# A change to a kernel

A Trainium2 kernel in raw Bass. Each change is traced through the code before it is run; then its result is given, and at the end why.

## The inputs

From the reference program:

~~~python
kernel_name = 'mk_xattn_ffn_d2_seqx_r8_9555c8'
~~~

The reference program's inputs, by name, type and shape:

~~~text
x: float32 [16, 128, 128]
ctx_1024: float32 [16, 77, 128]
L0_ffn_Wq: float32 [4, 128, 128]
L0_ffn_bq: float32 [4, 128]
L0_ffn_Wk: float32 [4, 128, 128]
L0_ffn_bk: float32 [4, 128]
L0_ffn_Wv: float32 [4, 128, 128]
L0_ffn_bv: float32 [4, 128]
L0_ffn_Wg1: float32 [128, 128]
L0_ffn_bg1: float32 [128]
L0_ffn_Wg2: float32 [128, 4]
L0_ffn_bg2: float32 [4]
L0_ffn_Wo: float32 [128, 128]
L0_ffn_bo: float32 [128]
L1_xattn_Wq: float32 [128, 128]
L1_xattn_Wk: float32 [128, 128]
L1_xattn_Wv: float32 [128, 128]
L1_xattn_Wo: float32 [128, 128]
L1_ffn_Wq: float32 [16, 128, 8]
L1_ffn_Wk: float32 [16, 128, 8]
L1_ffn_Wv: float32 [16, 128, 8]
L1_ffn_gate_W: float32 [128, 8]
L1_ffn_W1: float32 [8, 128, 512]
L1_ffn_b1: float32 [8, 512]
L1_ffn_W2: float32 [8, 512, 128]
L1_ffn_b2: float32 [8, 128]
L1_ffn_ln1_g: float32 [128]
L1_ffn_ln1_b: float32 [128]
L1_ffn_ln2_g: float32 [128]
L1_ffn_ln2_b: float32 [128]
~~~

## The kernel

This version passes the check below. Parts that the changes do not touch are left out, as marked.

~~~python
from contextlib import ExitStack
import numpy as np
import concourse.bass as bass
from concourse import mybir
F32 = mybir.dt.float32
F16 = mybir.dt.float16
ALU = mybir.AluOpType
ACT = mybir.ActivationFunctionType
X_AXIS = mybir.AxisListType.X
B, T, D, NKC = 16, 128, 128, 77
NH, HD = 16, 8
E0, E1, FF = 4, 8, 512
GROUP = 4
NS = 2
LANES = 2 * NS
SPS = GROUP // NS
W = SPS * T
NG = B // GROUP
CH = FF // 128
UNITS = E1 * CH
NQ = 4
NT = NH // NQ
VW = HD + 1
EPS = 1e-5
KEYS = {"B": T, "C": NKC, "D": T}
SCALE = {"B": HD ** -0.5, "C": HD ** -0.5, "D": D ** -0.5}
MASKED = -60000.0
PACK = (("ident", 128), ("w0", E0 * 3 * D), ("wg1", D), ("wo0", D), ("wq", D), ("wqp", D), ("wk", D), ("wkp", D),
        ("wv", D), ("wo1", D), ("dq", D), ("dk", D), ("dv", D), ("wg2", E0), ("gate", E1), ("bg1", 1),
        ("b0", 3 * E0), ("b1", UNITS), ("cos", T), ("sin", T), ("triL0", SPS * E0 * E0), ("triU0", SPS * E0 * E0),
        ("triL1", SPS * E1 * E1), ("triU1", SPS * E1 * E1))
PACK_AT, PACK_W = {}, 0
for _n, _w in PACK:
    PACK_AT[_n] = (PACK_W, PACK_W + _w)
    PACK_W += _w
ROWS = (("g1", D), ("b1", D), ("g2", D), ("b2", D), ("bg2", E0))
ROWS_AT, ROWS_W = {}, 0
for _n, _w in ROWS:
    ROWS_AT[_n] = (ROWS_W, ROWS_W + _w)
    ROWS_W += _w
HALF = (("ident16", 128), ("maskS", NT * T), ("maskST", NT * T), ("ones", NT * W), ("zeros", NT * W))
HALF_AT, HALF_W = {}, 0
for _n, _w in HALF:
    HALF_AT[_n] = (HALF_W, HALF_W + _w)
    HALF_W += _w
HOPS = (("ctxT", "A.xT", "A.s", "A.pT", "A.o", "B.xT", "B.hid", "B.lg", "B.qk", "B.v", "B.mt", "C.k", "C.v",
         "B.pv", "B.oT", "B.wo"),
        ("C.xT", "C.q", "C.mt", "C.pv", "C.oT", "C.wo",
         "D.xT", "D.qk", "D.v", "D.mt", "D.pv", "D.yT", "D.lg", "D.cT"))
NORMS = (("A", "B"), ("C", "D", "D2"))
LAYERS = (("B",), ("C", "D"))
UPP = SPS * NQ
LOW_DVE = (1, 3, 5)
BANKS, RING = 2, 4
STACK_DMAS = 3 * NT + 1
MAX_DMAS = NT
def way(half):
    def hop(t, name):
        return t, ("hop", name)
    def units(kind, t, L):
        return [(t + n * PITCH, (kind, L, n)) for n in range(UPP)]
    def exps(t, L):
        return (units("E", t, L) + units("PV", t + LAG, L)
                + [(t + PITCH * (n + 1) + 0.6, ("low", L, n)) for n in range(UPP)])
    def norm(t, n):
        return [(t, ("ln1", n)), (t + 2, ("ln2", n))]
    if half == 0:
        return ([(-4, ("load",)), hop(0, "ctxT")] + norm(0, "A")
                + [hop(3, "A.xT"), hop(4.5, "A.s"), hop(7, "A.pT"), hop(8.5, "A.o")] + norm(10, "B")
                + [hop(13, "B.xT"), hop(14.5, "B.hid"), hop(16, "B.lg"), hop(23, "B.qk"), (25, ("stack", "B")),
                   hop(26, "B.v")] + units("M", 37, "B") + [hop(46, "B.mt"), hop(48, "C.k"), hop(50, "C.v")]
                + exps(53, "B") + [hop(66, "B.pv"), hop(67.5, "B.oT"), hop(69, "B.wo")])
    return (norm(0, "C") + [hop(3, "C.xT"), hop(4.5, "C.q"), (8, ("stack", "C"))] + units("M", 19, "C")
            + [hop(28, "C.mt")] + exps(34, "C") + [hop(47, "C.pv"), hop(48.5, "C.oT"), hop(50, "C.wo")]
            + norm(51.5, "D") + [hop(54.5, "D.xT"), hop(56, "D.qk"), (58, ("stack", "D")), hop(59, "D.v")]
            + units("M", 70, "D") + [hop(79, "D.mt")] + exps(85, "D") + [hop(98, "D.pv")] + norm(99.5, "D2")
            + [(102.5, ("y",)), hop(104, "D.yT"), hop(105.5, "D.lg"), hop(109, "D.cT")])
def schedule():
    due = []
    for lane in range(LANES):
        for t, st in way(lane // NS):
            t += START[lane]
            due.append((t % PERIOD, lane // NS + int(t // PERIOD), (st[0], lane) + st[1:]))
    t = MOE_START
    due.append((t, 2, ("moe_start",)))
    for n in range(UNITS):
        due.append((t + (MOE_END - t) * (n + 0.5) / UNITS, 2, ("moe", n)))
    due.append((MOE_END, 2, ("moe_end",)))
    due.sort(key=lambda d: d[0])
    return [d[1:] for d in due]
PERIOD = 115.0
START = (7.0, 19.0, 0.0, 12.0)
PITCH = 1.0
LAG = 3.5
MOE_START, MOE_END = 8.5, 102.0
STEPS = schedule()
def numbers():
    counts = {"bank": 0, "E": 0, "low dve": 0, "low pool": 0}
    table = [{} for _ in range(NG)]
    for it in range(NG + 2):
        before = dict(counts)
        for age, st in STEPS:
            if 0 <= it - age < NG and st[0] in ("M", "E", "low"):
                kinds = {"M": ("bank",), "E": ("bank", "E"),
                         "low": ("low dve" if st[-1] in LOW_DVE else "low pool",)}[st[0]]
                for kind in kinds:
                    table[it - age][(kind,) + st] = counts[kind]
                    counts[kind] += 1
        if it == 2:
            per = {kind: counts[kind] - before[kind] for kind in counts}
    return table, per
NUMBERS, PER_ITERATION = numbers()
N_CONST = 7
LINKS = 102
def build(nc, x, ctx, pack, rows, half, w1, w2, b2, bo, out):
    with ExitStack() as stack:
        def sb(name, shape, dt=F32):
            return stack.enter_context(nc.sbuf_tensor(name, shape, dt))
        def sem(name):
            return stack.enter_context(nc.semaphore(name))
        def per_lane(make, name, *a):
            return [make(f"{name}{s}", *a) for s in range(LANES)]
        def first(make, name, *a):
            return [make(f"{name}{s}", *a) for s in range(NS)] + [None] * NS
        def second(make, name, *a):
            return [None] * NS + [make(f"{name}{s}", *a) for s in range(NS, LANES)]
# ... lines 127 to 136 left out
        neghalf = sb("neghalf", [128, GROUP])
        def P(name, rows_=128):
            a, b = PACK_AT[name]
            return pk[0:rows_, a:b]
        def R(name):
            a, b = ROWS_AT[name]
            return rw[:, a:b]
        def H(name):
            a, b = HALF_AT[name]
            return hf[:, a:b]
# ... lines 147 to 163 left out
        hid = first(sb, "hid", [128, SPS])
        hidw = first(sb, "hidw", [128, SPS, 128])
        lg = per_lane(sb, "lg", [128, SPS * E1])
# ... lines 167 to 182 left out
        hl = per_lane(sb, "hl", [128, 4, W], F16)
        hlC = first(sb, "hlC", [128, 4, W], F16)
        qk = per_lane(sb, "qk", [128, 2, NT, W], F16)
# ... lines 186 to 193 left out
        on = per_lane(sb, "on", [128, SPS, D])
        oT = per_lane(sb, "oT", [128, W])
# ... lines 196 to 202 left out
        yT = second(sb, "yT", [128, W])
        combT = second(sb, "combT", [E1, W])
        ring = RING * NT * T
        def in_ring(view):
            return view.rearrange("p (r w) -> p r w", r=RING)
# ... lines 208 to 223 left out
        bk = [stack.enter_context(nc.psum_tensor(f"bk{i}", [128, NT * T], F32)) for i in range(BANKS)]
        mb = [stack.enter_context(nc.psum_tensor(f"mb{i}", [128, 512], F32)) for i in range(LANES)]
        ub = stack.enter_context(nc.psum_tensor("ub", [128, GROUP * T], F32))
        db = stack.enter_context(nc.psum_tensor("db", [128, GROUP * D], F32))
        s_const = sem("s_const")
        s_w1hi, s_w1lo = sem("s_w1hi"), sem("s_w1lo")
        s_init_dve, s_init_pool = sem("s_init_dve"), sem("s_init_pool")
        s_ones = sem("s_ones")
        s_loaded = first(sem, "s_loaded")
        s_hop = per_lane(sem, "s_hop")
        s_read = per_lane(sem, "s_read")
        s_ve = per_lane(sem, "s_ve")
        s_rstd = per_lane(sem, "s_rstd")
        s_xn = per_lane(sem, "s_xn")
        s_nmA = first(sem, "s_nmA")
        s_hidw = first(sem, "s_hidw")
        s_lsub = per_lane(sem, "s_lsub")
        s_lexp = per_lane(sem, "s_lexp")
        s_wc = first(sem, "s_wc")
        s_qkf = first(sem, "s_qkf")
        s_hi = per_lane(sem, "s_hi")
        s_hl = per_lane(sem, "s_hl")
        s_stack = per_lane(sem, "s_stack")
        s_vhi = per_lane(sem, "s_vhi")
        s_m8 = per_lane(sem, "s_m8")
        s_max = per_lane(sem, "s_max")
        s_on = per_lane(sem, "s_on")
        s_xnb = second(sem, "s_xnb")
        s_y = second(sem, "s_y")
        s_base = second(sem, "s_base")
        s_comb = second(sem, "s_comb")
        s_full = [sem(f"s_full{i}") for i in range(BANKS)]
        s_free = [sem(f"s_free{i}") for i in range(BANKS)]
# ... lines 257 to 265 left out
        c_pool, c_poolF = sem("c_pool"), sem("c_poolF")
        def after(eng, s, value):
            if not (isinstance(value, int) and value <= 0):
                eng.wait_ge(s, value)
        def turn(lists, g, name):
            items = next(l for l in lists if name in l)
            return g * len(items) + items.index(name) + 1
        def hop(g, name):
            return turn(HOPS, g, name)
        def read(g, name):
            return hop(g, name) + 1
        def layer(g, L):
            return turn(LAYERS, g, L)
        def norm(g, N):
            return turn(NORMS, g, N)
        def values(s, L):
            return (vhiC[s % NS], vloC[s % NS]) if L == "C" else (vhi[s], vlo[s])
        def value_heads(t):
            return t[:, :, :, 0:HD].rearrange("p i h e -> p (i h) e")
        def bank_heads(bank, L):
            return bank[0:KEYS[L], 0:W].rearrange("p (n e) -> p n e", e=HD)
        def exp_unit(count, s, L, u):
            unit = ("E", s, L, u)
            return count("E", unit, RING)[0], count("E", unit)[1]
        def low_part(eng, count, st, done):
            _, s, L, u = st
            p, n = exp_unit(count, s, L, u)
            eng.wait_ge(s_exp, n + 1)
            nk = KEYS[L]
            eng.tensor_tensor(plo[0:nk, p, :], probs[0:nk, p, :], phi[0:nk, p, :], ALU.subtract
                              ).then_inc(done, 1)
        def run(eng, step, begin=None):
            def once(it):
                if begin:
                    begin(it)
                for age, st in STEPS:
                    if isinstance(it, int) and not 0 <= it - age < NG:
                        continue
                    def count(kind, unit, ring=1):
                        if isinstance(it, int):
                            n = NUMBERS[it - age][(kind,) + unit]
                            return n % ring, n // ring
                        n, per = NUMBERS[2 - age][(kind,) + unit], PER_ITERATION[kind]
                        assert NUMBERS[3 - age][(kind,) + unit] == n + per and per % ring == 0
                        return n % ring, it * (per // ring) + (n // ring - 2 * (per // ring))
                    step(it - age if age else it, count, st)
            for it in (0, 1):
                once(it)
            with eng.Fori(2, NG) as it:
                once(it)
            for it in (NG, NG + 1):
                once(it)
        block = stack.enter_context(nc.Block())
        @block.sync
        def _(sp):
            for dst, src in ((pk, pack), (hf, half), (w1f, w1), (w2f, w2), (b2f, b2), (bof, bo)):
                sp.dma_start(dst[:], src).then_inc(s_const, 16)
            sp.dma_start(rw[:], rows.partition_broadcast(128)).then_inc(s_const, 16)
            sp.wait_ge(s_const, N_CONST * 16)
            for s in range(LANES):
                sp.dma_start(qk[s][3:128:4, 1, :, :], H("ones")[0:32].rearrange("p (t w) -> p t w", t=NT)
                             ).then_inc(s_ones, 16)
            def step(g, count, st):
                kind = st[0]
                if kind == "load":
                    s = st[1]
                    after(sp, s_read[s], read(g - 1, "A.o"))
                    sp.sem_inc(s_passed[1], 1)
                    b0 = g * GROUP + s * SPS
                    sp.dma_start(xin[s][:], x[bass.ds(b0, SPS)].rearrange("b t d -> t b d")
                                 ).then_inc(s_loaded[s], 16)
                    sp.dma_start(cin[s][:], ctx[bass.ds(b0, SPS)].rearrange("b t d -> t b d")
                                 ).then_inc(s_loaded[s], 16)
                elif kind == "stack":
                    _, s, L = st
                    sp.wait_ge(s_hl[s], layer(g, L))
                    src = hlC[s - NS] if L == "C" else hl[s]
                    for t in range(NT):
                        rows_ = slice(32 * t, 32 * t + 32)
                        for r, pick in enumerate((src[rows_, 0:4:2, :], src[rows_, 0:4:3, :], src[rows_, 1:3, :])):
                            sp.dma_start(qk[s][r:128:4, :, t, :], pick).then_inc(s_stack[s], 16)
                    sp.dma_start(qk[s][3:128:4, 0, :, :], H("zeros")[0:32].rearrange("p (t w) -> p t w", t=NT)
                                 ).then_inc(s_stack[s], 16)
                elif kind == "hop" and st[2].endswith("mt"):
                    _, s, h = st
                    sp.wait_ge(s_read[s], read(g, h))
                    for t in range(NT):
                        sp.dma_start(qk[s][3:128:4, 0, t, :], mT[s][32 * t:32 * t + 32, :]
                                     ).then_inc(s_max[s], 16)
                elif kind == "moe_end":
                    sp.wait_ge(s_outb, g + 2)
                    sp.sem_inc(s_passed[1], 1)
                    sp.dma_start(out[bass.ds(g * GROUP, GROUP)].rearrange("b t d -> t b d"), outb[:]
                                 ).then_inc(s_store, 16)
            run(sp, step)
            sp.wait_ge(s_store, 1 + 16 * NG)
        @block.tensor
        def _(pe):
            mm = pe.matmul
            ident, ident16 = P("ident"), H("ident16")
            def hop_step(g, s, h):
                bank = mb[s]
                pe.wait_ge(s_read[s], hop(g, h))
                if h == "ctxT":
                    pe.wait_ge(s_loaded[s], 32 * (g + 1))
                    for i in range(SPS):
                        last = pe.transpose(bank[:, i * NKC:(i + 1) * NKC], cin[s][:, i, :], P("ident", NKC)[:, 0:NKC])
                elif h in ("A.xT", "B.xT", "C.xT", "D.xT"):
                    N = h[0]
                    pe.wait_ge(s_xn[s], norm(g, N))
                    src = xnD[s] if N == "D" else xn[s]
                    for i in range(SPS):
# ... lines 378 to 420 left out
                elif h.endswith("mt"):
                    pe.wait_ge(s_m8[s], layer(g, h[0]) * SPS)
                    half_bank = bank[:].bitcast(F16)
                    for i in range(SPS):
                        last = pe.transpose(half_bank[:, i * T:(i + 1) * T],
                                            m8[s][:, i, :, :].rearrange("p h e -> p (h e)"), ident16)
                elif h.endswith("oT"):
                    pe.wait_ge(s_on[s], layer(g, h[0]))
                    for i in range(SPS):
                        last = pe.transpose(bank[:, i * T:(i + 1) * T], on[s][:, i, :], ident)
# ... lines 431 to 445 left out
                    pe.wait_ge(s_comb[s], g + 1)
                    for i in range(SPS):
                        last = pe.transpose(bank[0:E1, i * T:(i + 1) * T], comb[:, (s - NS) * SPS + i, :], ident)
                last.then_inc(s_hop[s], 1)
            def stack_rows(s, n, q, t, i, width):
                return qk[s][32 * q:32 * q + 32, n, t, i * T:i * T + width]
            def weighted(g, count, s, L, u):
                i, q = divmod(u, NQ)
                if u == 0:
                    pe.wait_ge(s_read[s], hop(g, L + ".pv"))
                    if L == "C":
                        pe.wait_ge(s_read[s - NS], read(g, "C.v"))
                p, n = exp_unit(count, s, L, u)
                pe.wait_ge(s_exp, n + 1)
                if u in LOW_DVE:
                    pe.wait_ge(s_lodve, count("low dve", ("low", s, L, u))[1] + 1)
                else:
                    pe.wait_ge(s_lopool, count("low pool", ("low", s, L, u))[1] + 1)
                nk = KEYS[L]
                v_hi, v_lo = values(s, L)
                for t in range(NT):
                    h = NQ * t + q
                    o = mb[s][:, (i * NH + h) * VW:(i * NH + h + 1) * VW]
                    high, low = (e[0:nk, p, t * T:(t + 1) * T] for e in (phi, plo))
                    mm(o, high, v_hi[0:nk, i, h, :], start=True, stop=False)
                    mm(o, high, v_lo[0:nk, i, h, :], start=False, stop=False)
                    last = mm(o, low, v_hi[0:nk, i, h, :], start=False, stop=True)
                last.then_inc(s_pv, 1)
            def scores(g, count, st, q_first):
                _, s, L, u = st
                i, q = divmod(u, NQ)
                nk = KEYS[L]
                b, j = count("bank", st, BANKS)
                pe.wait_ge(s_free[b], j + 1)
                for t in range(NT):
                    qs, ks = stack_rows(s, 0, q, t, i, T), stack_rows(s, 1, q, t, i, nk)
                    o = bk[b][:, t * nk:(t + 1) * nk] if q_first else bk[b][0:nk, t * T:(t + 1) * T]
                    last = mm(o, qs if q_first else ks, ks if q_first else qs, start=L != "D" or t == 0,
                              stop=L != "D")
                if L == "D":
                    last = mm(bk[b][:], ident16, H("maskS" if q_first else "maskST"), start=False, stop=True)
                last.then_inc(s_full[b], 1)
            def down(g, k):
                e, c = divmod(k, CH)
                if c == 0:
                    pe.wait_ge(s_acc, g * (E1 + 1) + e + 2)
                pe.wait_ge(s_relu, g * UNITS + k + 2)
                for i in range(GROUP):
                    last = mm(db[:, i * D:(i + 1) * D], hT[:, k % 2, i * T:(i + 1) * T], w2f[:, k, :],
                              start=c == 0 and i == 0, stop=c == CH - 1, skip_group_check=True)
                last.then_inc(s_down, 1)
            def step(g, count, st):
                kind = st[0]
                if kind == "hop" and not st[2].endswith("pv"):
                    hop_step(g, st[1], st[2])
                elif kind == "M":
                    _, s, L, u = st
                    if u == 0:
                        pe.wait_ge(s_stack[s], layer(g, L) * 16 * STACK_DMAS)
                    scores(g, count, st, True)
                elif kind == "E":
                    _, s, L, u = st
                    if u == 0:
                        pe.wait_ge(s_max[s], layer(g, L) * 16 * MAX_DMAS)
                    scores(g, count, st, False)
                elif kind == "PV":
                    weighted(g, count, *st[1:])
                elif kind == "moe_start":
                    pe.wait_ge(s_acc, g * (E1 + 1) + 1)
                    for i in range(GROUP):
                        s = NS + i // SPS
                        if i % SPS == 0:
                            pe.wait_ge(s_read[s], read(g, "D.cT"))
                        last = mm(db[:, i * D:(i + 1) * D], combT[s][:, (i % SPS) * T:(i % SPS + 1) * T], b2f[:],
                                  start=True, stop=True)
                    last.then_inc(s_accinit, 1)
                    pe.wait_ge(s_y16, NS * (g + 1))
                elif kind == "moe":
                    k = st[1]
                    pe.wait_ge(s_relu, g * UNITS + k + 1)
                    a, b = k * 128, (k + 1) * 128
                    mm(ub[:], w1hi[:, a:b], yhi[:], start=True, stop=False)
                    mm(ub[:], w1hi[:, a:b], ylo[:], start=False, stop=False)
                    mm(ub[:], w1lo[:, a:b], yhi[:], start=False, stop=True).then_inc(s_up, 1)
                    if k:
                        down(g, k - 1)
                elif kind == "moe_end":
                    down(g, UNITS - 1)
            pe.wait_ge(s_const, N_CONST * 16)
            pe.wait_ge(s_w1lo, 1)
            pe.wait_ge(s_w1hi, 1)
            pe.wait_ge(s_init_dve, 1)
            pe.wait_ge(s_init_pool, 1)
            pe.wait_ge(s_ones, 16 * LANES)
            run(pe, step)
        @block.scalar
        def _(act):
            def hop_step(g, s, h):
                bank = mb[s]
                if h not in ("ctxT", "A.xT", "A.s", "A.pT", "C.v", "B.xT", "B.hid", "B.lg", "B.qk", "B.v", "B.mt",
                             "C.xT", "C.mt", "C.oT", "D.xT", "D.qk", "D.v", "D.mt", "D.yT", "D.lg"):
                    return
                if h in ("B.lg", "D.lg"):
                    n = SPS * (E0 if h == "B.lg" else E1)
                    act.wait_ge(s_lsub[s], g + 1)
                    act.activation(lexp[s][:, 0:n], lsub[s][:, 0:n], ACT.Exp).then_inc(s_lexp[s], 1)
                    return
                if h == "B.qk":
                    act.wait_ge(s_qkf[s], g + 1)
                    act.activation(hl[s][:, 0:4:2, :], qkf[s][:], ACT.Copy).then_inc(s_hi[s], 1)
                    return
                act.wait_ge(s_hop[s], hop(g, h))
                if h == "A.s":
                    act.wait_ge(s_nmA[s], g + 1)
                    for i in range(SPS):
                        last = act.activation(pA[s][:, i, :], bank[:, i * NKC:(i + 1) * NKC], ACT.Exp,
                                              bias=nmA[s][:, i:i + 1], accum_out=sumA[s][:, i:i + 1])
                elif h == "ctxT":
                    last = act.activation(ctxT[s][:], bank[:, 0:SPS * NKC], ACT.Copy)
                elif h == "B.xT":
                    for i in range(SPS):
                        last = act.activation(xnT[s][:, i * T:(i + 1) * T], bank[:, i * T:(i + 1) * T], ACT.Copy,
                                              accum_out=pooled[s][:, i:i + 1])
                elif h in ("A.xT", "C.xT", "D.xT"):
                    last = act.activation(xnT[s][:], bank[:, 0:W], ACT.Copy)
                elif h == "A.pT":
                    last = act.activation(pAT[s][:], bank[0:NKC, 0:W], ACT.Copy)
                elif h == "B.hid":
                    last = act.activation(hid[s][:], bank[:, 0:SPS], ACT.Relu, bias=P("bg1"), scale=1.0 / T)
                elif h in ("B.v", "D.v", "C.v"):
                    act.activation(value_heads(values(s, h[0])[0]), bank_heads(bank, h[0]), ACT.Copy
                                   ).then_inc(s_vhi[s], 1)
                    return
                elif h.endswith("mt"):
                    last = act.activation(mT[s][:], bank[:].bitcast(F16)[:, 0:W], ACT.Copy)
                elif h == "C.oT":
                    last = act.activation(oT[s][:], bank[:, 0:W], ACT.Copy)
                elif h == "D.qk":
                    act.activation(hl[s][:, 0:4:2, :], bank[:].rearrange("p (n w) -> p n w", n=2), ACT.Copy
                                   ).then_inc(s_hi[s], 1)
                    return
                elif h == "D.yT":
                    last = act.activation(yT[s][:], bank[:, 0:W], ACT.Copy)
                last.then_inc(s_read[s], 1)
            def step(g, count, st):
                kind = st[0]
                if kind == "hop":
                    hop_step(g, st[1], st[2])
                elif kind == "E":
                    _, s, L, u = st
                    nk = KEYS[L]
                    b, j = count("bank", st, BANKS)
                    p, n = exp_unit(count, s, L, u)
                    act.wait_ge(s_full[b], j + 1)
                    act.wait_ge(s_pv, n + 1)
                    act.activation(probs[0:nk, p, :], bk[b][0:nk, :], ACT.Exp, scale=SCALE[L]
                                   ).then_inc(s_free[b], 1)
                    act.wait_ge(s_free[b], j + 2)
                    act.activation(phi[0:nk, p, :], probs[0:nk, p, :], ACT.Copy).then_inc(s_exp, 1)
                elif kind == "moe":
                    k = st[1]
                    act.wait_ge(s_up, g * UNITS + k + 1)
                    act.wait_ge(s_down, g * UNITS + k + 1)
                    act.activation(hT[:, k % 2, :], ub[:], ACT.Relu, bias=P("b1")[:, k:k + 1]).then_inc(s_relu, 1)
            act.wait_ge(s_const, N_CONST * 16)
            act.wait_ge(s_init_dve, 1)
            run(act, step)
        @block.vector
        def _(dve):
            links = {"made": 0, "before": 0, "n": 0}
            def link(ins):
                links["n"] += 1
                ins.then_inc(c_dve, 1)
                dve.wait_ge(c_dve, links["before"] + links["n"])
            def top2(g, s, bank, E, dst, bias, triL, triU):
                n = SPS * E
                def v3(t):
                    return t[:, 0:n].rearrange("p (i e) -> p i e", i=SPS)
# ... lines 624 to 628 left out
                else:
                    ins = dve.tensor_copy(lg3, src)
                ins.then_inc(s_read[s], 1)
                dve.wait_ge(s_read[s], read(g, "B.lg" if E == E0 else "D.lg"))
                link(dve.tensor_reduce(lmax[s][:], lg3, X_AXIS, ALU.max))
                dve.tensor_tensor(sub3, lg3, lmax[s][:].unsqueeze(2).to_broadcast((128, SPS, E)),
# ... lines 635 to 653 left out
            def rope(g, s, h, n, hi, lo):
                bank = mb[s]
                dve.wait_ge(s_hop[s], hop(g, h))
                def v3(t):
                    return t[:, 0:SPS * n].rearrange("p (i w) -> p i w", i=SPS)
                cos = P("cos")[:, 0:n].unsqueeze(1).to_broadcast((128, SPS, n))
                sin = P("sin")[:, 0:n].unsqueeze(1).to_broadcast((128, SPS, n))
                dve.tensor_tensor(v3(rope1[s]), v3(bank), cos, ALU.mult)
                dve.tensor_tensor(v3(rope2[s]), bank[:, 256:256 + SPS * n].rearrange("p (i w) -> p i w", i=SPS), sin,
                                  ALU.mult).then_inc(s_read[s], 1)
                dve.wait_ge(s_read[s], read(g, h))
                link(dve.tensor_tensor(qkf[s][:, 0, 0:SPS * n], rope1[s][:, 0:SPS * n], rope2[s][:, 0:SPS * n],
                                          ALU.add))
                link(dve.tensor_copy(hi, v3(qkf[s][:, 0, :])))
                return dve.tensor_tensor(lo, v3(qkf[s][:, 0, :]), hi, ALU.subtract)
            def hop_step(g, count, s, h):
                bank = mb[s]
                halves = bank[:].rearrange("p (n w) -> p n w", n=2)
                if h == "A.s":
                    dve.wait_ge(s_hop[s], hop(g, h))
                    dve.tensor_reduce(nmA[s][:], bank[:, 0:SPS * NKC].rearrange("p (i k) -> p i k", i=SPS), X_AXIS,
                                      ALU.max, negate=True).then_inc(s_nmA[s], 1)
                elif h == "A.o":
                    dve.wait_ge(s_hop[s], hop(g, h))
                    link(dve.reciprocal(rinvA[s][:], sumA[s][:]))
                    for i in range(SPS):
                        last = dve.scalar_tensor_tensor(out=xs[s][:, i, :], in0=bank[:, i * D:(i + 1) * D],
                                                        scalar=rinvA[s][:, i:i + 1], in1=xin[s][:, i, :],
                                                        op0=ALU.mult, op1=ALU.add)
                    last.then_inc(s_read[s], 1)
                elif h == "C.k":
                    after(dve, s_stack[s + NS], layer(g - 1, "C") * 16 * STACK_DMAS)
                    k4 = hlC[s][:, 2:4, :].rearrange("p n (i w) -> p n i w", i=SPS)
                    link(rope(g, s, h, NKC, k4[:, 0, :, 0:NKC], k4[:, 1, :, 0:NKC]))
                elif h == "C.q":
                    q4 = hlC[s - NS][:, 0:2, :].rearrange("p n (i w) -> p n i w", i=SPS)
                    rope(g, s, h, T, q4[:, 0], q4[:, 1]).then_inc(s_hl[s], 1)
                elif h == "B.hid":
                    dve.wait_ge(s_read[s], read(g, h))
                    dve.tensor_copy(hidw[s][:], hid[s][:].unsqueeze(2).to_broadcast((128, SPS, 128))
                                    ).then_inc(s_hidw[s], 1)
                elif h == "B.lg":
                    dve.wait_ge(s_hop[s], hop(g, h))
                    link(top2(g, s, bank, E0, gw[s][:], R("bg2"), P("triL0"), P("triU0")))
                    w0 = P("w0").rearrange("p (e w) -> p e w", e=E0)
                    for e in range(E0):
# ... lines 700 to 707 left out
                        if e < E0 - 1:
                            link(ins)
                    ins.then_inc(s_wc[s], 1)
                    b0 = P("b0").rearrange("p (n e) -> p n e", n=3)
                    for n in range(3):
# ... lines 713 to 717 left out
                elif h == "B.qk":
                    dve.wait_ge(s_hop[s], hop(g, h))
                    dve.tensor_tensor(qkf[s][:].rearrange("p n (i w) -> p (n i) w", i=SPS),
                                      bank[:].rearrange("p (m w) -> p m w", w=T),
# ... lines 722 to 726 left out
                    dve.tensor_tensor(hl[s][:, 1:4:2, :], qkf[s][:], hl[s][:, 0:4:2, :], ALU.subtract
                                      ).then_inc(s_hl[s], 1)
                elif h == "D.qk":
                    dve.wait_ge(s_hi[s], g + 1)
# ... lines 731 to 776 left out
            def take_up(g, e):
                dve.wait_ge(s_down, g * UNITS + (e + 1) * CH + 2)
                for i in range(GROUP):
                    last = dve.scalar_tensor_tensor(out=acc[:, i, :], in0=db[:, i * D:(i + 1) * D],
                                                    scalar=comb[:, i, e:e + 1], in1=acc[:, i, :],
                                                    op0=ALU.mult, op1=ALU.add)
                last.then_inc(s_acc, 1)
                dve.wait_ge(s_acc, g * (E1 + 1) + e + 3)
            def norm_source(s, N):
                return {"A": xin[s], "B": xs[s], "C": xm[s - NS], "D": xs[s], "D2": on[s]}[N]
            def step(g, count, st):
                kind = st[0]
                if kind == "ln1":
# ... lines 790 to 796 left out
                    elif N == "C":
                        dve.wait_ge(s_read[s - NS], read(g, "B.wo"))
                    else:
                        dve.wait_ge(s_read[s], read(g, "C.wo"))
                    src = norm_source(s, N)
                    for i in range(SPS):
# ... lines 803 to 807 left out
                    link(ins)
                    dve.tensor_scalar(ve[s][:], mv[s][:, :, 1], EPS, None, ALU.add).then_inc(s_ve[s], 1)
                elif kind == "ln2":
                    _, s, N = st
                    dve.wait_ge(s_rstd[s], norm(g, N))
                    src = norm_source(s, N)
                    dst = {"D": xnD, "D2": z}.get(N, xn)[s]
# ... lines 815 to 818 left out
                elif kind == "y":
                    s = st[1]
                    dve.wait_ge(s_xn[s], norm(g, "D2"))
                    link(dve.tensor_tensor(zg[s][:], z[s][:], R("g1").unsqueeze(1).to_broadcast((128, SPS, D)),
                                              ALU.mult))
                    dve.wait_ge(s_xnb[s], g + 1)
                    dve.tensor_tensor(y[s][:], zg[s][:], xnb[s][:], ALU.add).then_inc(s_y[s], 1)
                elif kind == "M":
                    _, s, L, u = st
                    i, q = divmod(u, NQ)
                    nk = KEYS[L]
                    b, j = count("bank", st, BANKS)
                    dve.wait_ge(s_full[b], j + 1)
                    dve.tensor_reduce(negmax[s][:, i, q:NH:NQ], bk[b][:, 0:NT * nk].rearrange(
                        "p (t k) -> p t k", t=NT), X_AXIS, ALU.max, negate=True).then_inc(s_free[b], 1)
                    if q == NQ - 1:
                        dve.wait_ge(s_free[b], j + 2)
                        link(dve.tensor_copy(m8[s][:, i, :, 0], negmax[s][:, i, :]))
                        dve.tensor_tensor(m8[s][:, i, :, 1], negmax[s][:, i, :], m8[s][:, i, :, 0], ALU.subtract
                                          ).then_inc(s_m8[s], 1)
                elif kind == "low" and st[3] in LOW_DVE:
                    low_part(dve, count, st, s_lodve)
                elif kind == "hop":
                    hop_step(g, count, st[1], st[2])
                elif kind == "moe_start":
                    dve.wait_ge(s_accinit, g + 1)
                    dve.tensor_copy(acc[:].rearrange("p i d -> p (i d)"), db[:]).then_inc(s_acc, 1)
# ... lines 846 to 850 left out
                elif kind == "moe_end":
# ... lines 852 to 858 left out
                    link(ins)
                    dve.tensor_scalar(veF[:], mvF[:, :, 1], EPS, None, ALU.add).then_inc(s_veF, 1)
                    dve.wait_ge(s_rstdF, g + 1)
                    for i in range(GROUP):
                        last = dve.tensor_scalar(zF[:, i, :], acc[:, i, :], mvF[:, i, 0:1], rstdF[:, i:i + 1],
                                                 ALU.subtract, ALU.mult)
                    last.then_inc(s_zF, 1)
            def begin(it):
                if isinstance(it, int) and it == NG:
                    assert links["n"] == LINKS, links
                    links["made"] += (NG - 2) * LINKS
                else:
                    links["made"] += links["n"]
                links["before"] = links["made"] if isinstance(it, int) else it * LINKS + (links["made"] - 2 * LINKS)
                links["n"] = 0
# ... lines 874 to 893 left out
        def _(pool):
            pool.memset(neghalf[:], -0.5).then_inc(s_init_pool, 1)
            pool.wait_ge(s_init_pool, 1)
            pool.sem_inc(s_pv, RING)
            pool.sem_inc(s_relu, 1)
            pool.sem_inc(s_down, 2)
            pool.sem_inc(s_store, 1)
            pool.sem_inc(s_outb, 1)
            pool.wait_ge(s_const, N_CONST * 16)
            def step(g, count, st):
                kind = st[0]
                if kind == "ln1":
                    _, s, N = st
                    pool.wait_ge(s_ve[s], norm(g, N))
                    pool.tensor_tensor(rstd[s][:], ve[s][:], neghalf[:, 0:SPS], ALU.pow).then_inc(s_rstd[s], 1)
                elif kind == "stack" and st[2] == "D":
                    s = st[1]
                    pool.wait_ge(s_xn[s], norm(g, "D"))
                    pool.tensor_tensor(xnb[s][:], xnD[s][:], R("b1").unsqueeze(1).to_broadcast((128, SPS, D)),
                                       ALU.add).then_inc(s_xnb[s], 1)
                elif kind == "low" and st[3] not in LOW_DVE:
                    low_part(pool, count, st, s_lopool)
                elif kind == "y":
                    s = st[1]
                    pool.wait_ge(s_y[s], g + 1)
                    pool.wait_ge(s_read[s], read(g, "C.wo"))
                    pool.tensor_tensor(xy[s][:], xs[s][:], y[s][:], ALU.add).then_inc(c_pool, 1)
                    pool.wait_ge(c_pool, NS * g + s - NS + 1)
                    pool.wait_ge(s_outb, g + 1)
                    pool.tensor_tensor(base[s][:], xy[s][:], R("b2").unsqueeze(1).to_broadcast((128, SPS, D)),
                                       ALU.add).then_inc(s_base[s], 1)
                elif kind == "moe_end":
                    pool.wait_ge(s_veF, g + 1)
                    pool.tensor_tensor(rstdF[:], veF[:], neghalf[:], ALU.pow).then_inc(s_rstdF, 1)
                    pool.wait_ge(s_zF, g + 1)
                    pool.tensor_tensor(zgF[:], zF[:], R("g2").unsqueeze(1).to_broadcast((128, GROUP, D)),
                                       ALU.mult).then_inc(c_poolF, 1)
                    pool.wait_ge(c_poolF, g + 1)
                    pool.wait_ge(s_store, 16 * g + 1)
                    for s in range(NS):
                        pool.wait_ge(s_base[s + NS], g + 1)
                        a, b = s * SPS, (s + 1) * SPS
                        last = pool.tensor_tensor(outb[:, a:b, :], zgF[:, a:b, :], base[s + NS][:], ALU.add)
                    last.then_inc(s_outb, 1)
            run(pool, step)
def kernel(**inputs):
# ... lines 940 to 945 left out
    angle = np.outer(np.arange(T, dtype=f32), inv_freq).astype(f32)
    cos = np.tile(np.cos(angle).T, (2 * NH, 1)).astype(f32)
    sin = np.concatenate([-np.sin(angle).T, np.sin(angle).T])
    sin = np.tile(sin, (NH, 1)).astype(f32)
    low = np.tri(T, dtype=bool)
    mask = np.where(low, 0.0, MASKED).astype(np.float16)
    ones = np.zeros((128, NT * W), np.float16)
    ones[[i for i in range(32) if i % 8 < 2]] = 1.0
    half = {"ident16": np.eye(128, dtype=np.float16), "maskS": np.tile(mask, (1, NT)),
            "maskST": np.tile(mask.T, (1, NT)), "ones": ones, "zeros": np.zeros((128, NT * W), np.float16)}
    def tri(E, upper):
        m = np.triu(np.ones((E, E), f32), 1) if upper else np.tril(np.ones((E, E), f32), -1)
        return np.tile(m.reshape(1, -1), (128, SPS))
    w0 = np.stack([a[f"L0_ffn_W{n}"] for n in "qkv"], 2).transpose(1, 0, 2, 3).reshape(D, -1)
    b0 = np.stack([a[f"L0_ffn_b{n}"] for n in "qkv"], 0).transpose(2, 0, 1).reshape(D, -1)
    def heads(w):
        return w.transpose(1, 0, 2).reshape(D, D)
    pack = {"ident": np.eye(128, dtype=f32), "w0": w0, "wg1": a["L0_ffn_Wg1"], "wo0": a["L0_ffn_Wo"],
            "wq": a["L1_xattn_Wq"].T, "wqp": a["L1_xattn_Wq"][swap].T,
            "wk": a["L1_xattn_Wk"].T, "wkp": a["L1_xattn_Wk"][swap].T,
            "wv": a["L1_xattn_Wv"].T, "wo1": a["L1_xattn_Wo"].T,
            "dq": heads(a["L1_ffn_Wq"]), "dk": heads(a["L1_ffn_Wk"]), "dv": heads(a["L1_ffn_Wv"]),
            "wg2": a["L0_ffn_Wg2"], "gate": a["L1_ffn_gate_W"], "bg1": a["L0_ffn_bg1"].reshape(-1, 1), "b0": b0,
            "b1": a["L1_ffn_b1"].reshape(UNITS, 128).T, "cos": cos, "sin": sin,
# ... lines 970 to 983 left out
    args = {n: nc.dram_tensor(f"in_{n}", v.shape, mybir.dt.from_np(v.dtype), kind="ExternalInput").ap()
            for n, v in arrays.items()}
    out = nc.dram_tensor("out", (B, T, D), F32, kind="ExternalOutput").ap()
# ... lines 987 to 990 left out
~~~

## The check

Each version is built for the chip and then run in the instruction-level simulator with its race detector on. The run must end, and the outputs must be finite and agree with the reference within bounds. A version can fail by a data race, a semaphore race, a deadlock, NaN or inf, wrong values, a read of memory that it has not written, or a refusal by the build. The simulator fills memory that was never written with NaN and refuses most reads of bytes that still belong to an earlier tile.

## Change 1, to the kernel above

~~~diff
--- before.py
+++ after.py
@@ -27,7 +27,7 @@
 MASKED = -60000.0
 PACK = (("ident", 128), ("w0", E0 * 3 * D), ("wg1", D), ("wo0", D), ("wq", D), ("wqp", D), ("wk", D), ("wkp", D),
         ("wv", D), ("wo1", D), ("dq", D), ("dk", D), ("dv", D), ("wg2", E0), ("gate", E1), ("bg1", 1),
-        ("b0", 3 * E0), ("b1", UNITS), ("cos", T), ("sin", T), ("triL0", SPS * E0 * E0), ("triU0", SPS * E0 * E0),
+        ("b0", 3 * E0), ("ones", 1), ("b1", UNITS), ("cos", T), ("sin", T), ("triL0", SPS * E0 * E0), ("triU0", SPS * E0 * E0),
         ("triL1", SPS * E1 * E1), ("triU1", SPS * E1 * E1))
 PACK_AT, PACK_W = {}, 0
 for _n, _w in PACK:
@@ -38,7 +38,7 @@
 for _n, _w in ROWS:
     ROWS_AT[_n] = (ROWS_W, ROWS_W + _w)
     ROWS_W += _w
-HALF = (("ident16", 128), ("maskS", NT * T), ("maskST", NT * T), ("ones", NT * W), ("zeros", NT * W))
+HALF = (("ident16", 128), ("maskS", NT * T), ("maskST", NT * T), ("pick", NT * 4 * 128))
 HALF_AT, HALF_W = {}, 0
 for _n, _w in HALF:
     HALF_AT[_n] = (HALF_W, HALF_W + _w)
@@ -52,35 +52,42 @@
 UPP = SPS * NQ
 LOW_DVE = (1, 3, 5)
 BANKS, RING = 2, 4
-STACK_DMAS = 3 * NT + 1
+STACKINGS = 4
+STACK_DVE = (1,)
 MAX_DMAS = NT
 def way(half):
     def hop(t, name):
         return t, ("hop", name)
     def units(kind, t, L):
         return [(t + n * PITCH, (kind, L, n)) for n in range(UPP)]
-    def exps(t, L):
-        return (units("E", t, L) + units("PV", t + LAG, L)
-                + [(t + PITCH * (n + 1) + 0.6, ("low", L, n)) for n in range(UPP)])
     def norm(t, n):
         return [(t, ("ln1", n)), (t + 2, ("ln2", n))]
+    def stack(t, L):
+        return [(t + 0.8 * n, ("stack", L, n)) for n in range(STACKINGS)]
     if half == 0:
         return ([(-4, ("load",)), hop(0, "ctxT")] + norm(0, "A")
                 + [hop(3, "A.xT"), hop(4.5, "A.s"), hop(7, "A.pT"), hop(8.5, "A.o")] + norm(10, "B")
-                + [hop(13, "B.xT"), hop(14.5, "B.hid"), hop(16, "B.lg"), hop(23, "B.qk"), (25, ("stack", "B")),
-                   hop(26, "B.v")] + units("M", 37, "B") + [hop(46, "B.mt"), hop(48, "C.k"), hop(50, "C.v")]
-                + exps(53, "B") + [hop(66, "B.pv"), hop(67.5, "B.oT"), hop(69, "B.wo")])
-    return (norm(0, "C") + [hop(3, "C.xT"), hop(4.5, "C.q"), (8, ("stack", "C"))] + units("M", 19, "C")
-            + [hop(28, "C.mt")] + exps(34, "C") + [hop(47, "C.pv"), hop(48.5, "C.oT"), hop(50, "C.wo")]
-            + norm(51.5, "D") + [hop(54.5, "D.xT"), hop(56, "D.qk"), (58, ("stack", "D")), hop(59, "D.v")]
-            + units("M", 70, "D") + [hop(79, "D.mt")] + exps(85, "D") + [hop(98, "D.pv")] + norm(99.5, "D2")
-            + [(102.5, ("y",)), hop(104, "D.yT"), hop(105.5, "D.lg"), hop(109, "D.cT")])
+                + [hop(13, "B.xT"), hop(14.5, "B.hid"), hop(16, "B.lg"), hop(23, "B.qk")] + stack(25, "B")
+                + [hop(28, "B.v")] + units("M", 29, "B") + [hop(38, "B.mt"), hop(40, "C.k"), hop(42, "C.v")]
+                + units("E", 43, "B") + [hop(55.5, "B.pv"), hop(57, "B.oT"), hop(58.5, "B.wo")])
+    return (norm(0, "C") + [hop(3, "C.xT"), hop(4.5, "C.q")] + stack(7, "C") + units("M", 11, "C")
+            + [hop(20, "C.mt")] + units("E", 25, "C") + [hop(37.5, "C.pv"), hop(39, "C.oT"), hop(40.5, "C.wo")]
+            + norm(42, "D") + [hop(45, "D.xT"), hop(46.5, "D.qk")] + stack(48.5, "D") + [hop(51.5, "D.v")]
+            + units("M", 52, "D") + [hop(61, "D.mt")] + units("E", 66, "D") + [hop(78.5, "D.pv")] + norm(80, "D2")
+            + [(83, ("y",)), hop(84.5, "D.yT"), hop(86, "D.lg"), hop(90, "D.cT")])
 def schedule():
     due = []
+    def add(t, age, st):
+        due.append((t % PERIOD, age + int(t // PERIOD), st))
     for lane in range(LANES):
         for t, st in way(lane // NS):
-            t += START[lane]
-            due.append((t % PERIOD, lane // NS + int(t // PERIOD), (st[0], lane) + st[1:]))
+            add(t + START[lane], lane // NS, (st[0], lane) + st[1:])
+    exps = sorted(d for d in due if d[2][0] == "E")
+    for n, (t, age, st) in enumerate(exps):
+        place = exps[(n + RING - 1) % len(exps)][0] + (n + RING - 1) // len(exps) * PERIOD + 0.02
+        pv = min(t + LAG, place)
+        add(pv, age, ("PV",) + st[1:])
+        add(min(t + LOW_LAG, pv - 0.01), age, ("low",) + st[1:])
     t = MOE_START
     due.append((t, 2, ("moe_start",)))
     for n in range(UNITS):
@@ -88,11 +95,12 @@
     due.append((MOE_END, 2, ("moe_end",)))
     due.sort(key=lambda d: d[0])
     return [d[1:] for d in due]
-PERIOD = 115.0
-START = (7.0, 19.0, 0.0, 12.0)
+PERIOD = 95.0
+START = (9.0, 21.0, 0.0, 12.0)
 PITCH = 1.0
 LAG = 3.5
-MOE_START, MOE_END = 8.5, 102.0
+LOW_LAG = 1.6
+MOE_START, MOE_END = 9.5, 81.0
 STEPS = schedule()
 def numbers():
     counts = {"bank": 0, "E": 0, "low dve": 0, "low pool": 0}
@@ -100,8 +108,8 @@
     for it in range(NG + 2):
         before = dict(counts)
         for age, st in STEPS:
-            if 0 <= it - age < NG and st[0] in ("M", "E", "low"):
-                kinds = {"M": ("bank",), "E": ("bank", "E"),
+            if 0 <= it - age < NG and st[0] in ("stack", "M", "E", "low"):
+                kinds = {"stack": ("bank",), "M": ("bank",), "E": ("bank", "E"),
                          "low": ("low dve" if st[-1] in LOW_DVE else "low pool",)}[st[0]]
                 for kind in kinds:
                     table[it - age][(kind,) + st] = counts[kind]
@@ -228,7 +236,6 @@
         s_const = sem("s_const")
         s_w1hi, s_w1lo = sem("s_w1hi"), sem("s_w1lo")
         s_init_dve, s_init_pool = sem("s_init_dve"), sem("s_init_pool")
-        s_ones = sem("s_ones")
         s_loaded = first(sem, "s_loaded")
         s_hop = per_lane(sem, "s_hop")
         s_read = per_lane(sem, "s_read")
@@ -243,7 +250,6 @@
         s_qkf = first(sem, "s_qkf")
         s_hi = per_lane(sem, "s_hi")
         s_hl = per_lane(sem, "s_hl")
-        s_stack = per_lane(sem, "s_stack")
         s_vhi = per_lane(sem, "s_vhi")
         s_m8 = per_lane(sem, "s_m8")
         s_max = per_lane(sem, "s_max")
@@ -284,6 +290,8 @@
             return t[:, :, :, 0:HD].rearrange("p i h e -> p (i h) e")
         def bank_heads(bank, L):
             return bank[0:KEYS[L], 0:W].rearrange("p (n e) -> p n e", e=HD)
+        def stack_part(s, u):
+            return qk[s][:, u // 2, u % 2 * 2:u % 2 * 2 + 2, :].rearrange("p t w -> p (t w)")
         def exp_unit(count, s, L, u):
             unit = ("E", s, L, u)
             return count("E", unit, RING)[0], count("E", unit)[1]
@@ -322,9 +330,6 @@
                 sp.dma_start(dst[:], src).then_inc(s_const, 16)
             sp.dma_start(rw[:], rows.partition_broadcast(128)).then_inc(s_const, 16)
             sp.wait_ge(s_const, N_CONST * 16)
-            for s in range(LANES):
-                sp.dma_start(qk[s][3:128:4, 1, :, :], H("ones")[0:32].rearrange("p (t w) -> p t w", t=NT)
-                             ).then_inc(s_ones, 16)
             def step(g, count, st):
                 kind = st[0]
                 if kind == "load":
@@ -336,16 +341,6 @@
                                  ).then_inc(s_loaded[s], 16)
                     sp.dma_start(cin[s][:], ctx[bass.ds(b0, SPS)].rearrange("b t d -> t b d")
                                  ).then_inc(s_loaded[s], 16)
-                elif kind == "stack":
-                    _, s, L = st
-                    sp.wait_ge(s_hl[s], layer(g, L))
-                    src = hlC[s - NS] if L == "C" else hl[s]
-                    for t in range(NT):
-                        rows_ = slice(32 * t, 32 * t + 32)
-                        for r, pick in enumerate((src[rows_, 0:4:2, :], src[rows_, 0:4:3, :], src[rows_, 1:3, :])):
-                            sp.dma_start(qk[s][r:128:4, :, t, :], pick).then_inc(s_stack[s], 16)
-                    sp.dma_start(qk[s][3:128:4, 0, :, :], H("zeros")[0:32].rearrange("p (t w) -> p t w", t=NT)
-                                 ).then_inc(s_stack[s], 16)
                 elif kind == "hop" and st[2].endswith("mt"):
                     _, s, h = st
                     sp.wait_ge(s_read[s], read(g, h))
@@ -449,6 +444,21 @@
                 last.then_inc(s_hop[s], 1)
             def stack_rows(s, n, q, t, i, width):
                 return qk[s][32 * q:32 * q + 32, n, t, i * T:i * T + width]
+            def stacking(g, count, st):
+                _, s, L, u = st
+                n, t0 = u // 2, u % 2 * 2
+                if u == 0:
+                    pe.wait_ge(s_hl[s], layer(g, L))
+                src = hlC[s - NS] if L == "C" else hl[s]
+                b, j = count("bank", st, BANKS)
+                pe.wait_ge(s_free[b], j + 1)
+                for t in (t0, t0 + 1):
+                    for part in range(2):
+                        m = t * 4 + 2 * n + part
+                        pick = H("pick")[:, m * 128:(m + 1) * 128]
+                        last = mm(bk[b][:, (t - t0) * W:(t - t0 + 1) * W], pick, src[:, 2 * n + part, :],
+                                  start=part == 0, stop=part == 1)
+                last.then_inc(s_full[b], 1)
             def weighted(g, count, s, L, u):
                 i, q = divmod(u, NQ)
                 if u == 0:
@@ -498,10 +508,14 @@
                 kind = st[0]
                 if kind == "hop" and not st[2].endswith("pv"):
                     hop_step(g, st[1], st[2])
+                elif kind == "stack":
+                    stacking(g, count, st)
                 elif kind == "M":
                     _, s, L, u = st
                     if u == 0:
-                        pe.wait_ge(s_stack[s], layer(g, L) * 16 * STACK_DMAS)
+                        for n in range(STACKINGS - BANKS, STACKINGS):
+                            b, j = count("bank", ("stack", s, L, n), BANKS)
+                            pe.wait_ge(s_free[b], j + 2)
                     scores(g, count, st, True)
                 elif kind == "E":
                     _, s, L, u = st
@@ -536,7 +550,6 @@
             pe.wait_ge(s_w1hi, 1)
             pe.wait_ge(s_init_dve, 1)
             pe.wait_ge(s_init_pool, 1)
-            pe.wait_ge(s_ones, 16 * LANES)
             run(pe, step)
         @block.scalar
         def _(act):
@@ -591,6 +604,15 @@
                 kind = st[0]
                 if kind == "hop":
                     hop_step(g, st[1], st[2])
+                elif kind == "stack" and st[3] not in STACK_DVE:
+                    _, s, L, u = st
+                    b, j = count("bank", st, BANKS)
+                    act.wait_ge(s_full[b], j + 1)
+                    if u < 2:
+                        ins = act.activation(stack_part(s, u), bk[b][:], ACT.Copy)
+                    else:
+                        ins = act.activation(stack_part(s, u), bk[b][:], ACT.Identity, bias=P("ones"))
+                    ins.then_inc(s_free[b], 1)
                 elif kind == "E":
                     _, s, L, u = st
                     nk = KEYS[L]
@@ -682,7 +704,6 @@
                                                         op0=ALU.mult, op1=ALU.add)
                     last.then_inc(s_read[s], 1)
                 elif h == "C.k":
-                    after(dve, s_stack[s + NS], layer(g - 1, "C") * 16 * STACK_DMAS)
                     k4 = hlC[s][:, 2:4, :].rearrange("p n (i w) -> p n i w", i=SPS)
                     link(rope(g, s, h, NKC, k4[:, 0, :, 0:NKC], k4[:, 1, :, 0:NKC]))
                 elif h == "C.q":
@@ -836,6 +857,10 @@
                         link(dve.tensor_copy(m8[s][:, i, :, 0], negmax[s][:, i, :]))
                         dve.tensor_tensor(m8[s][:, i, :, 1], negmax[s][:, i, :], m8[s][:, i, :, 0], ALU.subtract
                                           ).then_inc(s_m8[s], 1)
+                elif kind == "stack" and st[3] in STACK_DVE:
+                    b, j = count("bank", st, BANKS)
+                    dve.wait_ge(s_full[b], j + 1)
+                    dve.tensor_copy(stack_part(st[1], st[3]), bk[b][:]).then_inc(s_free[b], 1)
                 elif kind == "low" and st[3] in LOW_DVE:
                     low_part(dve, count, st, s_lodve)
                 elif kind == "hop":
@@ -906,7 +931,7 @@
                     _, s, N = st
                     pool.wait_ge(s_ve[s], norm(g, N))
                     pool.tensor_tensor(rstd[s][:], ve[s][:], neghalf[:, 0:SPS], ALU.pow).then_inc(s_rstd[s], 1)
-                elif kind == "stack" and st[2] == "D":
+                elif kind == "stack" and st[2:] == ("D", 0):
                     s = st[1]
                     pool.wait_ge(s_xn[s], norm(g, "D"))
                     pool.tensor_tensor(xnb[s][:], xnD[s][:], R("b1").unsqueeze(1).to_broadcast((128, SPS, D)),
@@ -949,10 +974,14 @@
     sin = np.tile(sin, (NH, 1)).astype(f32)
     low = np.tri(T, dtype=bool)
     mask = np.where(low, 0.0, MASKED).astype(np.float16)
-    ones = np.zeros((128, NT * W), np.float16)
-    ones[[i for i in range(32) if i % 8 < 2]] = 1.0
+    pick = np.zeros((128, NT, 4, 128), np.float16)
+    for part, places in enumerate(((0, 1), (2,), (0, 2), (1,))):
+        for r in places:
+            for row in range(128):
+                pick[row, row // 32, part, 4 * (row % 32) + r] = 1.0
+    ones = np.array([[float(p % 4 == 3 and p // 4 % HD < 2)] for p in range(128)], f32)
     half = {"ident16": np.eye(128, dtype=np.float16), "maskS": np.tile(mask, (1, NT)),
-            "maskST": np.tile(mask.T, (1, NT)), "ones": ones, "zeros": np.zeros((128, NT * W), np.float16)}
+            "maskST": np.tile(mask.T, (1, NT)), "pick": pick.reshape(128, -1)}
     def tri(E, upper):
         m = np.triu(np.ones((E, E), f32), 1) if upper else np.tril(np.ones((E, E), f32), -1)
         return np.tile(m.reshape(1, -1), (128, SPS))
@@ -960,7 +989,7 @@
     b0 = np.stack([a[f"L0_ffn_b{n}"] for n in "qkv"], 0).transpose(2, 0, 1).reshape(D, -1)
     def heads(w):
         return w.transpose(1, 0, 2).reshape(D, D)
-    pack = {"ident": np.eye(128, dtype=f32), "w0": w0, "wg1": a["L0_ffn_Wg1"], "wo0": a["L0_ffn_Wo"],
+    pack = {"ident": np.eye(128, dtype=f32), "ones": ones, "w0": w0, "wg1": a["L0_ffn_Wg1"], "wo0": a["L0_ffn_Wo"],
             "wq": a["L1_xattn_Wq"].T, "wqp": a["L1_xattn_Wq"][swap].T,
             "wk": a["L1_xattn_Wk"].T, "wkp": a["L1_xattn_Wk"][swap].T,
             "wv": a["L1_xattn_Wv"].T, "wo1": a["L1_xattn_Wo"].T,
~~~

### Trace

**Step 1, the hunks in order.**
- PACK gains `("ones", 1)`. HALF loses `ones` and `zeros`, 1024 fp16 columns each, and gains `pick`, 4*4*128 = 2048 columns.
- `STACK_DMAS` goes. `STACKINGS = 4` and `STACK_DVE = (1,)` arrive. `way` and `schedule` get new times, `PERIOD = 95`, and PV and low places computed from the sorted E list.
- `numbers` counts a bank use for each stack unit.
- `s_ones` and `s_stack` go, with their waits on PE and DVE. `stack_part` is new.
- Sync loses the stacking DMAs and the ones DMA.
- PE gains `stacking` into `bk[b]`. M at u == 0 waits on `s_free`.
- ACT copies units 0, 2, 3 into `qk`. DVE copies unit 1. Pool's xnb step keys on `("D", 0)`.
- The host builds `pick` and a [128,1] `ones`.

**Step 2, does `pick` rebuild the old layout?** The old DMAs put source row 32t+i at partition 4i+r. Row r=0 took indices 0 and 2, r=1 took 0 and 3, r=2 took 1 and 2. So index 0 goes to r 0,1; index 1 to r 2; index 2 to r 0,2; index 3 to r 1. The new tuple `((0, 1), (2,), (0, 2), (1,))` is that. `m = t * 4 + 2 * n + part` indexes the reshaped (t, part) pair. Example: row 37 is t=1, i=5, destination 20+r. Each output has one nonzero product, so fp16 values survive exactly. Row r=3 gets zero, replacing `zeros`.

**Step 3, the ones row.** The old form wrote K partitions 4i+3 for i%8 < 2. The new bias is `p % 4 == 3 and p // 4 % HD < 2`, the same partitions. It is added for u 2 and 3 only, which `u // 2` maps to n=1. A [128,1] fp32 bias in SBUF is a legal ACTIVATE operand, and ACT has waited for `s_const`.

**Step 4, shapes and PSUM bits.** `bk[b]` is 512 fp32, one bank. t0 fills columns 0:256 and t0+1 fills 256:512. Does the second `start=True` damage the first half? The Trainium skill's PSUM page says it clears bits over the bank, not data. The first half has already stopped accumulating, so it stays intact. `stack_part` covers 2*256 = 512 elements.

**Step 5, bank numbers.** Per iteration there are 4*6 = 24 stack, 48 M and 48 E uses, 120 in all, even. E is 48, divisible by 4. The keys are `("bank","stack",s,L,n)` in both the table and `count`. The M step looks up stack numbers with its own age. Lane 3 D stacks at 60.5 to 62.9 and M starts at 64. Lane 2 C stacks at 7 to 9.4 and M starts at 11. No pair crosses 95, so the ages agree.

**Step 6, does M wait for units 0 and 1?** It waits only for units 2 and 3, and foreign uses may interleave. Let unit 3 have bank number c. PE issued c after c-2 was free, and c-1 after c-3 was free. So everything up to c-2 is free. Unit 1 is at most c-2, and unit 2 is waited for explicitly. DVE's copy is covered. ACT and DVE both increment `s_free[b]`, but each use needs the previous free, so the increments are chained.

**Step 7, reuse of `qk`.** ACT and DVE overwrite after `s_full[b] >= j+1`, raised by a PE matmul later in PE's order than the earlier layer's E reads. Matmuls complete in program order by the TensorE page. The mT DMA writes row 3 of n=0 after `s_read` of `mt`, which follows the M units and so the copies. E waits `s_max`, so a later stack also follows that DMA.

**Step 8, the wait removed from C.k.** Can DVE write `hlC[s]` while PE still stacks group g-1? Lane 2 stacks C at 7 to 9.4 with age 1, and lane 0 runs C.k at 49 with age 0. Lane 3 stacks at 19 to 21.4, and lane 1's C.k is at 61. `rope` waits `s_hop[s]` for C.k(g), a PE instruction after that stacking. The old DMA reader is gone, so this wait closes it. For `hl`, the rewrite at B.qk or D.qk likewise follows a later PE hop.

**Step 9, the E ring.** E times are lane 2 25..32, lane 3 37..44, lane 0 52..59, lane 1 64..71, lane 2 66..73, lane 3 78..85. Lanes 1 and 2 tie at 66..71. In both sorts lane 1 comes first, so numbering and order agree. PV times never decrease, so `s_pv` counts in E order.

**Step 10, does a tie deadlock?** Number from 64: a0=64, a1=65, a2 and a3=66, a4 and a5=67. ACT's a5 needs PV(a1), placed at a4+0.02 = 67.02, after a5's scores on PE. Between them comes lane 3's M at 67. If a4, a5, M take banks c, c+1, c+2, M needs only c, freed by ACT's a4. That needs PV(a0), at 66.02. PE then reaches PV(a1). Its low is at 66.6 on DVE, before this point. A use c+3 before 67.02 would block, but no other lane has one. At 68 the pattern is the same, with low(a3) at 67.6 and PV(a3) at 68.02. MoE steps need only earlier relu counts. No cycle.

**Step 11, other order under the new period.** Lane 3's y falls at 95, so t=0, age 2. The `c_pool` sequence remains lane 2, lane 3, per group. Lane 2's y at 83 waits `s_outb` from moe_end at 81, earlier. Lane 3's D.cT is at 7, before MOE_START 9.5. Lane 2's yT at 84.5 and D.lg at 86 follow moe_end. PV before `.pv`: lane 0's last E is 59, PV 62.5, hop 64.5. `xm` is read by lane 2's C.wo at 40.5, before B.wo at 67.5. No `link` call is added or removed, so 102 stands.

**Step 12, unwritten columns.** C.k writes `0:NKC` of each 128-wide half of `hlC`'s K, and the matmul now streams columns 77..127 too. The old DMA also read them. The init lines are left out, so whether `hlC` is cleared cannot be seen. If not, the NaN would stay in columns that scores with `nk = 77` never read, yet a matmul on never-written bytes could be flagged. This remains open.

**Step 13, packing.** The dictionary puts `ones` after `ident`, PACK puts it after `b0`. The concatenation is left out. Joining by PACK names is right; joining by dictionary order would shift the weights. Open as well. The growth in space is 4 bytes per partition.

**Step 14, weighing.** No printed line yields a failure. The riskiest new access is the `hlC` rewrite without the stack wait, closed by `dve.wait_ge(s_hop[s], hop(g, h))` in `rope`. The remaining doubt is in steps 12 and 13, on lines left out. The forecast is a pass.

Verdict before the run: it passes the check (chance of passing: 77 in 100).

### Result

The version passed the check.

## Why change 1 passed

A near version failed with a data race:

~~~text
PsumBankConflict: PSUM bank conflict (core 0): PE WRITE(bk0) and the earlier PE WRITE(bk0) both use PSUM bank 0, partitions 0-31, and nothing orders them: the earlier instruction is PE instruction #31 and engine PE is only synchronized with PE instructions through #29. PSUM collision: two Tensor Engine matmuls from different row tiles (stationary operands at SBUF partitions 0 and 32, tiling mode 32x128) write the same PSUM bank quadrant (partitions 0-127 and 0-127) without ordering. The PE array runs different row tiles of one tiling mode concurrently; on trn2 this is NRT error 1004 (PSUM_COLLISION) at 4 or more fp32 columns per matmul and silently wrong sums at 1-2 columns.
[cut]
~~~

From that version to this one (the hunks that bear on the fault; 3 others are left out):

~~~diff
--- before.py
+++ after.py
@@ -39,5 +39,5 @@
     ROWS_AT[_n] = (ROWS_W, ROWS_W + _w)
     ROWS_W += _w
-HALF = (("ident16", 128), ("maskS", NT * T), ("maskST", NT * T), ("pick", 4 * 128))
+HALF = (("ident16", 128), ("maskS", NT * T), ("maskST", NT * T), ("pick", NT * 4 * 128))
 HALF_AT, HALF_W = {}, 0
 for _n, _w in HALF:
@@ -449,8 +454,8 @@
                 pe.wait_ge(s_free[b], j + 1)
                 for t in (t0, t0 + 1):
-                    rows_ = slice(32 * t, 32 * t + 32)
                     for part in range(2):
-                        pick = H("pick")[rows_, (2 * n + part) * 128:(2 * n + part + 1) * 128]
-                        last = mm(bk[b][:, (t - t0) * W:(t - t0 + 1) * W], pick, src[rows_, 2 * n + part, :],
+                        m = t * 4 + 2 * n + part
+                        pick = H("pick")[:, m * 128:(m + 1) * 128]
+                        last = mm(bk[b][:, (t - t0) * W:(t - t0 + 1) * W], pick, src[:, 2 * n + part, :],
                                   start=part == 0, stop=part == 1)
                 last.then_inc(s_full[b], 1)
@@ -970,9 +975,9 @@
     low = np.tri(T, dtype=bool)
     mask = np.where(low, 0.0, MASKED).astype(np.float16)
-    pick = np.zeros((128, 4, 128), np.float16)
+    pick = np.zeros((128, NT, 4, 128), np.float16)
     for part, places in enumerate(((0, 1), (2,), (0, 2), (1,))):
         for r in places:
             for row in range(128):
-                pick[row, part, 4 * (row % 32) + r] = 1.0
+                pick[row, row // 32, part, 4 * (row % 32) + r] = 1.0
     ones = np.array([[float(p % 4 == 3 and p // 4 % HD < 2)] for p in range(128)], f32)
     half = {"ident16": np.eye(128, dtype=np.float16), "maskS": np.tile(mask, (1, NT)),
~~~

The place most easily broken is `stacking` on PE. Each unit issues four matmuls into one bank, `bk[b]`, for t0 and t0+1, with nothing between them but the queue.

The near version sliced both operands with `rows_ = slice(32 * t, 32 * t + 32)`. Its stationary operands therefore started at SBUF partitions 0 and 32 for the first unit, exactly the pair of row tiles in the message. Both write bank 0 across output partitions 0-127. The message does not print the source lines, so the t=0 and t=1 matmuls of one unit are the likely pair. Disjoint columns do not help: the skill's PSUM page says two TensorE writes from different row tiles of one tiling mode into one bank and quadrant collide, even though queue order holds.

The passing version uses `pick = H("pick")[:, m * 128:(m + 1) * 128]` and `src[:, 2 * n + part, :]`, so every stationary operand of `stacking` spans all 128 rows and its matmuls no longer use different row tiles. The row choice moves into data: `pick[row, row // 32, part, 4 * (row % 32) + r] = 1.0` is zero outside block t, so each output still has at most one nonzero product. The `pick` entry of `HALF` grows to `NT * 4 * 128` columns to hold four matrices for each t.

Three hunks of the near diff are left out as not bearing on the fault. The message concerns PE against PE in one bank, and the printed hunks remove that pair of row tiles.

On a chip. No chip run of this version is shown, and a pass in the simulator leaves that open.

The trace in hindsight. The forecast was right, but the trace never asked which rows the stacking matmuls occupy. Step 4 examined two matmul groups in one bank only for cleared bits; step 2 checked the full-height `pick` as data, not as protection. Step 8 correctly closed the removed C.k wait, and step 14 ranked that highest, while the near run shows the row-tile risk.

Step 10 is false in "MoE steps need only earlier relu counts": the code also waits on `s_acc`, `s_accinit`, `s_up`, `s_down`, `s_y16` and `s_read`. Its E and PV times recount correctly. Steps 12 and 13 rested on left-out lines; the pass settles, for the simulator, that no unwritten read was flagged and that the packing gave right values.

To carry over. When DMA row shuffles become selection matmuls, check the start partition and height of each stationary operand: 32-row slices at different partitions, in one tiling mode, must not write one PSUM bank quadrant unordered, even in disjoint columns.
